# A change to a kernel

A Trainium2 kernel in raw Bass. Each change is traced through the code before it is run; then its result is given, and at the end why.

## The inputs

From the reference program:

~~~python
kernel_name = 'mk_gnn_resnorm_d1_gnn_r8_42d599'
_drawn_inputs = setup_inputs
def setup_inputs(seed: int=0):
    np.random.seed(seed)
    _w = jnp.asarray
    def _rec_inputs():
        import jax
        import jax.numpy as jnp
        _gk = jax.random.key(seed)
        x = -0.000202 + 1 * jax.random.normal(jax.random.fold_in(_gk, 1), (6250, 128), jnp.float32)
        src = jax.random.randint(jax.random.fold_in(_gk, 2), (100000,), 0, 6250, jnp.int32)
        dst = jnp.minimum((6250 * jax.random.uniform(jax.random.fold_in(_gk, 3), (100000,)) ** 2.0).astype(jnp.int32), 49999)
        _o = jnp.argsort(dst, stable=True)
        src = src[_o]
        dst = dst[_o]
        return (x, src, dst)
    x, src, dst = _rec_inputs()
    def _L0_gnn_setup():
        import jax, jax.numpy as jnp
        import numpy as np
        N_NODES = 6250
        N_EDGES = 100000
        NODE_DIM = 128
        HIDDEN = 256
        def _glorot(key, shape):
            fan_in, fan_out = (shape[0], shape[1])
            lim = np.sqrt(6.0 / (fan_in + fan_out)).astype(np.float32)
            return jax.random.uniform(key, shape, jnp.float32, -lim, lim)
        key = jax.random.key(seed)
        ks = jax.random.split(key, 12)
        node_features = jax.random.normal(ks[0], (N_NODES, NODE_DIM), jnp.float32)
        edge_index = jax.random.randint(ks[1], (2, N_EDGES), 0, N_NODES, jnp.int64)
        return {'node_features': node_features, 'edge_index': edge_index, 'Wm1': _glorot(ks[2], (2 * NODE_DIM, HIDDEN)), 'bm1': jnp.zeros((HIDDEN,), jnp.float32), 'Wm2': _glorot(ks[3], (HIDDEN, HIDDEN)), 'bm2': jnp.zeros((HIDDEN,), jnp.float32), 'Wm3': _glorot(ks[4], (HIDDEN, NODE_DIM)), 'bm3': jnp.zeros((NODE_DIM,), jnp.float32), 'Wn1': _glorot(ks[5], (2 * NODE_DIM, HIDDEN)), 'bn1': jnp.zeros((HIDDEN,), jnp.float32), 'Wn2': _glorot(ks[6], (HIDDEN, NODE_DIM)), 'bn2': jnp.zeros((NODE_DIM,), jnp.float32)}
    _L0_gnn_all = _L0_gnn_setup()
    _L0_gnn_in = {k: v for k, v in _L0_gnn_all.items() if k in ('Wm1', 'bm1', 'Wm2', 'bm2', 'Wm3', 'bm3', 'Wn1', 'bn1', 'Wn2', 'bn2')}
    del _L0_gnn_all
    return {'x': x, 'src': src, 'dst': dst, 'L0_gnn_Wm1': _L0_gnn_in['Wm1'], 'L0_gnn_bm1': _L0_gnn_in['bm1'], 'L0_gnn_Wm2': _L0_gnn_in['Wm2'], 'L0_gnn_bm2': _L0_gnn_in['bm2'], 'L0_gnn_Wm3': _L0_gnn_in['Wm3'], 'L0_gnn_bm3': _L0_gnn_in['bm3'], 'L0_gnn_Wn1': _L0_gnn_in['Wn1'], 'L0_gnn_bn1': _L0_gnn_in['bn1'], 'L0_gnn_Wn2': _L0_gnn_in['Wn2'], 'L0_gnn_bn2': _L0_gnn_in['bn2']}
def setup_inputs(seed=0):
    import zlib
    import numpy as np
    out = dict(_drawn_inputs(seed))
    spreads = {'L0_gnn_bm1': (0.0, 0.79),
     'L0_gnn_bm2': (0.0, 0.382),
     'L0_gnn_bm3': (0.0, 0.382),
     'L0_gnn_bn1': (0.0, 0.1),
     'L0_gnn_bn2': (0.0, 0.1)}
    factors = {}
    for name, (base, spread) in spreads.items():
        noise = np.random.default_rng([zlib.crc32(name.encode()), seed]).standard_normal(out[name].shape)
        drawn = base * np.exp(spread * noise) if base else spread * noise
        out[name] = jnp.asarray(drawn.astype(out[name].dtype))
    for name, factor in factors.items():
        out[name] = (out[name] * factor).astype(out[name].dtype)
    return out
~~~

## The kernel

This version passes the check below. Parts that the changes do not touch are left out, as marked.

~~~python
from contextlib import ExitStack
import numpy as np
import concourse.bass as bass
from concourse import mybir
F32 = mybir.dt.float32
F32R = mybir.dt.float32r
I32 = mybir.dt.int32
I16 = mybir.dt.int16
ALU = mybir.AluOpType
ACT = mybir.ActivationFunctionType
AX = mybir.AxisListType
P = 128
TB = 2
EB = TB * P
U = 4
R = 4
RB = 4
RC = 2
SPAN = 64
EPS = 1e-5
WHY = "worked out from nodes' numbers"
def gnn_layer(nc, x, src, dst, Wm1, bm1, Wm2, bm2, Wm3, bm3, Wn1, bn1, Wn2, bn2, out):
    N, D = x.shape
    (E,) = src.shape
    H = Wm1.shape[1]
    KH = H // P
    NW = -(-N // P)
    NLAST = N - (NW - 1) * P
    NB = -(-E // EB)
    NB = -(-NB // U) * U
    GR = 4
    BG = NB // GR
    NI = NB // U
    PAD_DST = NW * P - 1
    GW = 4
    NG = -(-NW // GW)
    HC = H + 2
    NFE = (NW * P - 1) // SPAN
    assert D == P and H == 2 * P and BG <= P and NI >= 3 and NW >= 4 and NW * P > N
    assert NW <= 64 and NFE < 128 and U == R and U % RB == 0 and U == 2 * RC
    a_table = nc.dram_tensor("a_table", [NW * P, H], F32, kind="Internal").ap()
    b_table = nc.dram_tensor("b_table", [(NW * P + SPAN) * 2, H], F32, kind="Internal").ap()
    rel_dram = nc.dram_tensor("rel_dram", [NB, EB], I16, kind="Internal").ap()
    mm_dram = nc.dram_tensor("mm_dram", [NB, 2], I32, kind="Internal").ap()
    with ExitStack() as ctx:
        def sb(name, shape, dt):
            return ctx.enter_context(nc.sbuf_tensor(name, shape, dt))
        def sem(name):
            return ctx.enter_context(nc.semaphore(name))
        f_x = sb("f_x", [P, NW, D], F32)
        agg = sb("agg", [P, NW * HC], F32)
        iota16 = sb("iota16", [P, TB, P], I16)
        node_half_i = sb("node_half_i", [P, NFE + 1], I32)
        node_half = sb("node_half", [P, NFE + 1], F32)
        first_node = sb("first_node", [P, NW], F32)
        src_idx = sb("src_idx", [P, NB * TB], I32)
        dst_col = sb("dst_col", [P, NB * TB], F32)
        words_sp = sb("words_sp", [1, NB], I32)
        words_act = sb("words_act", [1, NB + 8], I32)
        words_pe = sb("words_pe", [1, NB + 8], I32)
        words_dve = sb("words_dve", [1, NB + 8], I32)
        w2 = sb("w2", [P, 2, KH, H], F32R)
        b2_bc = sb("b2_bc", [P, TB, H], F32)
        b1_rows = sb("b1_rows", [2, 2 * H], F32R)
        b3_rows = sb("b3_rows", [2, D], F32R)
        bn2_rows = sb("bn2_rows", [2, D], F32R)
        w3 = sb("w3", [P, KH, D], F32)
        wn1 = sb("wn1", [P, 2, H], F32)
        wn2 = sb("wn2", [P, KH, D], F32)
        bn1_col = sb("bn1_col", [P, KH], F32)
        ones2 = sb("ones2", [2, P], F32R)
# ... lines 72 to 81 left out
        FAR = 2
        WORK = 16800
        work = sb("work", [P, WORK], F32)
        bank = [ctx.enter_context(nc.psum_tensor(f"bank{i}", [P, 512], F32)) for i in range(8)]
        SUM, SUM_MORE = 4, 5
# ... lines 87 to 89 left out
        class Carve:
            def __init__(self, region, limit):
                self.region, self.at, self.limit = region, 0, limit
            def __call__(self, *shape):
                cols = int(np.prod(shape))
                v = self.region[:, self.at:self.at + cols]
                self.at += cols
                assert self.at <= self.limit, self.at
                if len(shape) == 2:
                    return v.rearrange("p (a b) -> p a b", a=shape[0])
                if len(shape) == 3:
                    return v.rearrange("p (a b c) -> p a b c", a=shape[0], b=shape[1])
                if len(shape) == 4:
                    return v.rearrange("p (a b c d) -> p a b c d", a=shape[0], b=shape[1], c=shape[2])
                return v
        carve = Carve(a_edge[:, :, :].rearrange("p a h -> p (a h)"), R * TB * H)
        edges_in = carve(2 * GR * EB).bitcast(I32)
        carve = Carve(work, WORK)
        row_win = carve(2 * NB).bitcast(I32)
        row_in = carve(2 * NB).bitcast(I32)
        row_far = carve(NB + 2).bitcast(I32)
        row_more = carve(NB).bitcast(I32)
        row_flush = carve(NB).bitcast(I32)
        row_cross = carve(NB).bitcast(I32)
        edges_f = carve(2 * GR, EB)
        rel_win = carve(GR, EB)
        rel16 = carve(GR * EB // 2).bitcast(I16)
        rows_in = carve(H + 2 * D)
        rows_hi = carve(H + 2 * D)
        rows_lo = carve(H + 2 * D)
        minmax = carve(2 * GR)
        minmax_i = carve(2 * GR).bitcast(I32)
        first_win = carve(GR).bitcast(I32)
        first_of_win = carve(GR)
        w_stage = carve(4 * H)
# ... lines 125 to 127 left out
        carve = Carve(work, WORK)
# ... lines 129 to 148 left out
        s_lo = sem("s_bias_parts")
        s_split = sem("s_weights_split")
        s_ef = sem("s_edges_as_float")
        s_mm = sem("s_min_max")
        s_wi = sem("s_min_max_int")
        s_rel = sem("s_edges_relative")
        s_scr = sem("s_scratch_stored")
        s_row = sem("s_rows_loaded")
        s_rw = sem("s_words_made")
        s_et = sem("s_edges_transposed")
        s_ec = sem("s_edge_columns")
        s_x = [sem(f"s_x_loaded{g}") for g in range(NG)]
        s_xz = sem("s_last_x_zeroed")
        s_xt = sem("s_x_transposed")
        s_xh = sem("s_x_hi")
        s_xl = sem("s_x_lo")
        s_ab = sem("s_ab_product")
        s_ac = sem("s_a_copied")
        s_as = [sem(f"s_a_stored{k}") for k in range(2)]
# ... lines 168 to 186 left out
        s_seed = sem("s_b2_in_bank")
        s_h2h = sem("s_h2_hi")
        s_h2l = sem("s_h2_lo")
        s_oh = sem("s_onehot_made")
        s_ohm = sem("s_further_onehot_made")
        s_sg = sem("s_segments_summed")
        s_sgm = sem("s_further_segments_summed")
        s_add = sem("s_sums_added")
        s_fin = sem("s_sums_finished")
        s_fw = sem("s_final_weights_loaded")
        s_f1 = sem("s_count_clamped")
        s_f2 = sem("s_count_inverted")
        s_fm = sem("s_mean")
        s_fmt = sem("s_mean_transposed")
        s_fc = sem("s_features_copied")
        s_fcx = sem("s_final_x_copied")
        s_fr = sem("s_mask_row")
        s_fg = sem("s_message_product")
        s_fa = sem("s_message_copied")
# ... lines 206 to 216 left out
        def size(g):
            return min(GW, NW - g * GW) if 0 <= g < NG else 0
        def x_parts(g):
            return 1 if g < NG - 1 else 1 + (size(g) > 1)
        def pair(g, q):
            return 2 * g + q + 1
        def bodies(e, body):
            body(0)
            with nc.Fori(1, NI - 1, engines=bass.OrderedEngineSet([e.engine]), head_slot={e.engine: 0}) as i:
                body(i)
            body(NI - 1)
        def there(i, k):
            return not isinstance(i, int) or 0 <= U * i + k < NB
        def steps(i):
            return range(U + 3) if isinstance(i, int) and i == NI - 1 else range(U)
        def load_words(e, words, first, n, top):
            return nc.values_load_multi_w_load_instructions(
                words[0:1, bass.ds(first, n)], engines=[e.engine], min_val=0, max_val=top,
                skip_runtime_bounds_check_because=WHY)[1]
        def within(v, low, top):
            return nc.s_assert_within(v, low, top, skip_runtime_bounds_check_because=WHY)
        ACT_TOP = PAD_DST + 2**13 * NFE
        PE_TOP = NFE + 128 * (NW - 1)
        DVE_TOP = (NW - 1) + 64 + 128 * NFE + 2**14 * (NW - 1) + 2**20
        full = E // EB
        assert (GR - 1) * BG <= full
        loads = []
        for n in range(2):
            for g in range(GR):
                rows = min(full - g * BG, BG)
                if rows:
                    loads.append((n, g, 0, rows, EB))
            if E % EB:
                loads.append((n, GR - 1, rows, 1, E % EB))
        NPAIR = pair(NG - 1, (size(NG - 1) + 1) // 2 - 1)
        block = ctx.enter_context(nc.Block())
        @block.sync
        def _(sp):
            def load_x(g):
                n = size(g)
                whole = n if g < NG - 1 else n - 1
                if whole:
                    sp.dma_start(f_x[:, g * GW:g * GW + whole, :],
                                 x[g * GW * P:(g * GW + whole) * P, :].rearrange("(w p) d -> p w d", p=P)
                                 ).then_inc(s_x[g], 16)
                if whole < n:
                    sp.wait_ge(s_xz, 1)
                    sp.dma_start(f_x[0:NLAST, NW - 1, :], x[N - NLAST:N, :]).then_inc(s_x[g], 16)
            for g in range(2):
                load_x(g)
# ... lines 267 to 304 left out
            for k in range(2):
                sp.wait_ge(s_bs[k], 16 * ((NG + 1 - k) // 2))
            sp.wait_ge(s_rw, 10)
            def body(i):
                first = load_words(sp, words_sp, i * U, U, PAD_DST)
                for k in range(U):
                    if there(i, k - RB):
                        sp.wait_ge(s_ex, i * U + (k - RB + (2 if k % 2 == 0 else 1)))
                    if k % 2 == 0:
                        sp.dma_start(rel[:, k // 2, :].rearrange("p (b e) -> p b e", b=2),
                                     rel_dram[bass.ds(i * U + k, 2), :].partition_broadcast(P)
                                     ).then_inc(s_rc[k // 2], 16)
                    sp.dma_start(b_win[:, k % RB, :].bitcast(F32),
                                 b_table[bass.ds(first[k] * 2, P), :]).then_inc(s_bw[k % RB], 16)
# ... lines 319 to 329 left out
            for k in range(2):
                sp.wait_ge(s_fst[k], 16 * ((NG + 1 - k) // 2 + (k == last and size(NG - 1) > 1)))
        @block.gpsimd
        def _(pool):
            pool.memset(edges_in[:, (GR - 1) * EB:GR * EB], PAD_DST).then_inc(s_pad, 1)
            pool.memset(edges_in[:, (2 * GR - 1) * EB:2 * GR * EB], 0).then_inc(s_pad, 1)
            pool.memset(f_x[:, NW - 1, :], 0.0).then_inc(s_xz, 1)
            pool.memset(ident[:, :], 0.0).then_inc(s_zeros, 1)
            pool.wait_ge(s_zeros, 1)
# ... lines 339 to 348 left out
            pool.memset(zeros[:, :], 0.0).then_inc(s_const, 1)
            pool.memset(words_act[0:1, :], 0).then_inc(s_wz, 1)
            pool.memset(words_pe[0:1, :], 0).then_inc(s_wz, 1)
            pool.memset(words_dve[0:1, :], 0).then_inc(s_wz, 1)
            pool.memset(row_flush[0:1, :], 1).then_inc(s_wz, 1)
            pool.memset(row_far[0:1, :], 0).then_inc(s_const, 1)
            pool.wait_ge(s_edges, 16 * len(loads))
            pool.tensor_copy(edges_f[0:BG, :, :], edges_in[0:BG, :].rearrange("p (g e) -> p g e", g=2 * GR)
                             ).then_inc(s_ef, 1)
# ... lines 358 to 360 left out
            pool.wait_ge(s_ec, GR)
            pool.wait_ge(s_rw, 10)
            for b in range(NB):
                if b >= R:
# ... lines 365 to 371 left out
        def _(act):
# ... lines 373 to 384 left out
            for g in range(NG + 1):
# ... lines 386 to 396 left out
                for q in range((n + 1) // 2):
                    m = min(n - 2 * q, 2)
                    k = (g - 1) % 2
                    act.wait_ge(s_ab, pair(g - 1, q))
                    if g >= 3 and q == 0:
                        act.wait_ge(s_as[k], (g - 1) // 2 * 16)
                        act.wait_ge(s_bs[k], (g - 1) // 2 * 16)
                    act.copy(a_out[:, k, 2 * q:2 * q + m, :],
                             bank[2 + q][:, 0:m * H].rearrange("p (w h) -> p w h", h=H)).then_inc(s_ac, 1)
                    act.copy(b_out[:, k, 2 * q:2 * q + m, 0, :].bitcast(F32R),
                             bank[4 + q][:, 0:m * H].rearrange("p (w h) -> p w h", h=H)).then_inc(s_bh, 1)
            act.wait_ge(s_b2, 32)
            act.wait_ge(s_bits, 3)
            act.wait_ge(s_rw, 10)
            more = act.alloc_register("far_rows_act")
            act.reg_mov(more, 1)
            def load_far(word):
                with act.If(word > 2**13 - 1):
                    with act.Fori(1, within(word >> 13, 1, NFE) + 1) as j:
                        act.wait_ge(s_exf, more)
                        act.reg_add(more, more, 1)
                        node = within((word & (2**13 - 1)) + j * SPAN, 0, NW * P)
                        act.dma_start(b_far[:, :].bitcast(F32), b_table[bass.ds(node * 2, P), :]
                                      ).then_inc(s_bf, 16)
            def body(i):
                if isinstance(i, int) and i == 0:
                    load_far(load_words(act, words_act, 0, 1, ACT_TOP)[0])
                word = load_words(act, words_act, i * U + 1, U, ACT_TOP)
                for k in steps(i):
                    if there(i, k):
                        act.wait_ge(s_ex, i * U + (k + 1))
                        act.activation(h1[:, k % 2, 0, :], bank[k % 2][:, :], ACT.Relu).then_inc(s_h1h, 1)
                        if there(i, k - 2):
                            act.wait_ge(s_h2l, i * U + (k - 1))
                        act.copy(bank[2 + k % 2][:, :], b2_bc[:, :, :].rearrange("p t h -> p (t h)")
                                 ).then_inc(s_seed, 1)
                    if there(i, k - 1):
                        act.wait_ge(s_w2, i * U + k)
                        act.activation(h2_hi[:, (k - 1) % 2, :, 0:H],
                                       bank[2 + (k - 1) % 2][:, :].rearrange("p (t h) -> p t h", t=TB),
                                       ACT.Relu).then_inc(s_h2h, 1)
                    if there(i, k) and there(i, k + 1):
                        load_far(word[k])
            bodies(act, body)
            for g in range(NG + 4):
                n = size(g - 1)
                if n:
                    act.wait_ge(s_fg, g)
                    if g >= 3:
                        act.wait_ge(s_fh, g - 2)
                    act.copy(f_msg[:, (g - 1) % 2, 0:n * P], bank[4][:, 0:n * P]).then_inc(s_fa, 1)
                n = size(g)
# ... lines 449 to 469 left out
        def _(dve):
# ... lines 471 to 481 left out
            for to, a in ([(b1_rows[:, j * H:(j + 1) * H], slice(0, H)) for j in range(2)]
                          + [(b3_rows[:, :], slice(H, H + D))]
                          + [(bn2_rows[:, :], slice(H + D, H + 2 * D))]):
                dve.scalar_tensor_tensor(to, rows_lo[0:2, a], ident[0:2, 1:2], rows_hi[0:2, a],
                                         ALU.mult, ALU.add).then_inc(s_split, 1)
            dve.tensor_single_scalar(node_half_i[:, :], node_half_i[:, :], 1, ALU.arith_shift_right
                                     ).then_inc(s_half, 1)
            dve.wait_ge(s_half, 1)
            dve.tensor_copy(node_half[:, :], node_half_i[:, :]).then_inc(s_half, 1)
            def split_w2():
                dve.wait_ge(s_hi, 3)
                dve.tensor_tensor(w2[:, 1, :, :].rearrange("p k h -> p (k h)"), w_stage[:, 2 * H:4 * H],
                                  w2[:, 0, :, :].rearrange("p k h -> p (k h)").bitcast(F32), ALU.subtract
                                  ).then_inc(s_w2s, 1)
            def find_windows():
                dve.wait_ge(s_ef, 1)
                dst_f = edges_f[0:BG, 0:GR, :]
                for n, op in enumerate((ALU.min, ALU.max)):
                    dve.tensor_reduce(minmax[0:BG, n:2 * GR:2], dst_f, AX.X, op).then_inc(s_mm, 1)
                dve.wait_ge(s_mm, 2)
                dve.tensor_copy(minmax_i[0:BG, :], minmax[0:BG, :]).then_inc(s_wi, 1)
# ... lines 503 to 515 left out
            def make_words():
# ... lines 517 to 520 left out
                dve.tensor_single_scalar(row_win[0:1, :], row_in[0:1, :], 7, ALU.arith_shift_right
                                         ).then_inc(s_rw, 1)
                dve.tensor_copy(words_sp[0:1, :], lowest).then_inc(s_rw, 1)
                dve.tensor_tensor(far, highest, lowest, ALU.subtract).then_inc(s_rw, 1)
                dve.wait_ge(s_rw, 3)
                dve.tensor_single_scalar(far, far, 6, ALU.arith_shift_right).then_inc(s_rw, 1)
                dve.tensor_tensor(row_more[0:1, :], high_win, low_win, ALU.subtract).then_inc(s_rw, 1)
                dve.tensor_tensor(row_flush[0:1, 0:NB - 1], row_win[0:1, 2:2 * NB:2], row_win[0:1, 0:2 * NB - 2:2],
                                  ALU.not_equal).then_inc(s_rw, 1)
                dve.wait_ge(s_rw, 6)
                dve.scalar_tensor_tensor(words_act[0:1, 0:NB], far, float(2**13), lowest, ALU.mult, ALU.add
                                         ).then_inc(s_rw, 1)
                dve.scalar_tensor_tensor(words_pe[0:1, 3:3 + NB], row_more[0:1, :], 128.0, words_pe[0:1, 3:3 + NB],
                                         ALU.mult, ALU.add).then_inc(s_rw, 1)
                dve.scalar_tensor_tensor(words_dve[0:1, 3:3 + NB], row_more[0:1, :], float(2**14), low_win,
                                         ALU.mult, ALU.add).then_inc(s_rw, 1)
                dve.tensor_scalar(row_cross[0:1, :], row_more[0:1, :], 1.0, None, ALU.min).then_inc(s_wz, 1)
                dve.wait_ge(s_rw, 9)
                dve.wait_ge(s_wz, 5)
                dve.tensor_tensor(words_pe[0:1, 0:NB], words_pe[0:1, 0:NB], far, ALU.add).then_inc(s_wz, 1)
                dve.tensor_tensor(row_flush[0:1, :], row_flush[0:1, :], row_cross[0:1, :], ALU.max).then_inc(s_wz, 1)
                dve.scalar_tensor_tensor(words_dve[0:1, 2:2 + NB], row_cross[0:1, :], float(2**20),
                                         words_dve[0:1, 2:2 + NB], ALU.mult, ALU.add).then_inc(s_wz, 1)
                dve.wait_ge(s_wz, 8)
                dve.scalar_tensor_tensor(words_dve[0:1, 3:3 + NB], row_flush[0:1, :], 64.0,
                                         words_dve[0:1, 3:3 + NB], ALU.mult, ALU.add).then_inc(s_wz, 1)
                dve.wait_ge(s_wz, 9)
                dve.scalar_tensor_tensor(words_dve[0:1, 0:NB], row_far[0:1, 1:1 + NB], 128.0,
                                         words_dve[0:1, 0:NB], ALU.mult, ALU.add).then_inc(s_rw, 1)
            for g in range(NG + 1):
                if g == 1:
                    split_w2()
                if g == 2:
                    find_windows()
                if g == 8:
                    make_words()
                n = size(g)
                if n:
                    dve.wait_ge(s_xh, g + 1)
# ... lines 560 to 562 left out
                for q in range((n + 1) // 2):
                    m = min(n - 2 * q, 2)
                    dve.wait_ge(s_bh, pair(g - 1, q))
                    both = b_out[:, (g - 1) % 2, 2 * q:2 * q + m, :, :]
# ... lines 567 to 577 left out
            dve.wait_ge(s_zero, 1)
            dve.wait_ge(s_rw, 10)
            dve.wait_ge(s_bits, 3)
            dve.memset(bank[SUM][:, :], 0.0).then_inc(s_sz, 1)
# ... lines 582 to 589 left out
            def make_onehot_t(k):
                at = k % 2 * EB
                dve.tensor_scalar(onehot_t[:, k % 2, :], rel[:, k // 2 % RC, at:at + EB],
                                  node_half[:, 0:1], None, ALU.is_equal).then_inc(s_ot, 1)
            def make_far_onehot_t(k, j):
                dve.wait_ge(s_exf, far_t)
                dve.reg_add(far_t, far_t, 1)
                at = k % 2 * EB
                dve.tensor_scalar(onehot_t[:, FAR, :], rel[:, k // 2 % RC, at:at + EB],
                                  node_half[:, bass.ds(j, 1)], None, ALU.is_equal).then_inc(s_otf, 1)
            def far_onehots_t(k, word):
                with dve.Fori(1, within((word >> 7) & 127, 1, NFE) + 1) as j:
                    make_far_onehot_t(k, j)
            def make_onehot(slot, i, k, w, done):
                dve.scalar_tensor_tensor(
                    onehot[:, slot, :, :], iota16[:, :, :], first_node[:, bass.ds(w, 1)],
                    dst_col[:, bass.ds(i * (U * TB) + k * TB, TB)].unsqueeze(2).to_broadcast([P, TB, P]),
                    ALU.add, ALU.is_equal).then_inc(done, 1)
            def make_further_onehot(i, k, j):
                dve.reg_add(more, more, 1)
                make_onehot(FAR, i, k, j, s_ohm)
            def add_sums(b, w):
                dve.reg_add(added, added, 1)
                sums = agg[:, bass.ds(w * HC, HC)]
                return dve.tensor_tensor(sums, bank[b][:, 0:HC], sums, ALU.add).then_inc(s_add, 1)
            def finish_sums(i, k, word):
                w = word & 63
                further = (word >> 14) & 63
                dve.wait_ge(s_sg, i * U + (k + 1))
                add_sums(SUM, within(w, 0, NW - 1))
                dve.reg_mov(summed, added)
                with dve.If(further > 0):
                    dve.wait_ge(s_sgm, more)
                    add_sums(SUM_MORE, within(w + 1, 1, NW - 1))
                    with dve.If(further > 1):
                        with dve.Fori(2, within(further, 2, NW - 1) + 1) as j:
                            dve.wait_ge(s_add, added)
                            make_further_onehot(i, k, j)
                            dve.wait_ge(s_sgm, more)
                            add_sums(SUM_MORE, within(w + j, 1, NW - 1))
                dve.wait_ge(s_add, summed)
                dve.memset(bank[SUM][:, 0:HC], 0.0).then_inc(s_add, 1)
                dve.reg_add(added, added, 1)
                dve.wait_ge(s_add, added)
                dve.nop().then_inc(s_fin, 1)
            dve.reg_mov(added, 1)
            dve.nop().then_inc(s_add, 1)
            def body(i):
                words = load_words(dve, words_dve, i * U, len(steps(i)), DVE_TOP)
                if isinstance(i, int) and i == 0:
                    dve.wait_ge(s_rc[0], 16)
                    make_onehot_t(0)
                    word = load_words(dve, words_act, 0, 1, ACT_TOP)[0]
                    with dve.If(word > 2**13 - 1):
                        with dve.Fori(1, within(word >> 13, 1, NFE) + 1) as j:
                            make_far_onehot_t(0, j)
                for k in steps(i):
                    word = words[k]
                    if there(i, k) and there(i, k + 1):
                        if (k + 1) % 2 == 0:
                            dve.wait_ge(s_rc[(k + 1) // 2 % RC], (i + (k + 1) // U) * 16 + 16)
                        make_onehot_t(k + 1)
                    if there(i, k - 2):
                        dve.wait_ge(s_h2h, i * U + (k - 1))
                        dve.scalar_tensor_tensor(h2_lo[:, k % 2, :, :],
                                                 bank[2 + k % 2][:, :].rearrange("p (t h) -> p t h", t=TB),
                                                 0.0, h2_hi[:, k % 2, :, 0:H].bitcast(F32),
                                                 ALU.max, ALU.subtract).then_inc(s_h2l, 1)
                    if there(i, k):
                        dve.wait_ge(s_h1h, i * U + (k + 1))
                        dve.scalar_tensor_tensor(h1[:, k % 2, 1, :], bank[k % 2][:, :], 0.0,
                                                 h1[:, k % 2, 0, :].bitcast(F32), ALU.max, ALU.subtract
                                                 ).then_inc(s_h1l, 1)
                    if there(i, k - 3):
                        with dve.If((word & 64) > 0):
                            finish_sums(i, k - 3, word)
                    if there(i, k - 2):
                        make_onehot(k % 2, i, k - 2, 0, s_oh)
                        with dve.If(word > 2**20 - 1):
                            make_further_onehot(i, k - 2, 1)
                    if there(i, k) and there(i, k + 1):
                        with dve.If((word & (127 * 2**7)) > 0):
                            far_onehots_t(k + 1, word)
            bodies(dve, body)
            agg3 = agg[:, :].rearrange("p (w c) -> p w c", c=HC)
            def reciprocal_counts(g):
                n, k = size(g), g % 2
                dve.tensor_scalar(f_cnt[:, k, 0:n], agg3[:, g * GW:g * GW + n, H:H + 1]
                                  .rearrange("p w o -> p (w o)"), 1.0, None, ALU.max).then_inc(s_f1, 1)
                dve.wait_ge(s_f1, g + 1)
                dve.reciprocal(f_rec[:, k, 0:n], f_cnt[:, k, 0:n]).then_inc(s_f2, 1)
            def means(g):
                n, k = size(g), g % 2
                for j in range(n):
                    ins = dve.tensor_scalar(f_mean[:, k, j, :], agg[:, (g * GW + j) * HC:(g * GW + j + 1) * HC],
                                            f_rec[:, k, j:j + 1], None, ALU.mult)
                ins.then_inc(s_fm, 1)
            reciprocal_counts(0)
            dve.wait_ge(s_f2, 1)
            means(0)
            for g in range(NG + 5):
# ... lines 691 to 694 left out
                if n:
# ... lines 696 to 699 left out
                    dve.scalar_tensor_tensor(y.rearrange("p (w d) -> p w d", d=D),
                                             f_x[:, (g - 4) * GW:(g - 4) * GW + n, :], 2.0,
                                             bank[7][:, 0:n * D].rearrange("p (w d) -> p w d", d=D),
                                             ALU.mult, ALU.add).then_inc(s_fy, 1)
                    dve.wait_ge(s_fy, g - 3)
                    for j in range(n):
# ... lines 706 to 712 left out
                if n:
# ... lines 714 to 716 left out
                    dve.tensor_scalar(f_ve[:, k, 0:n], f_mv[:, k, 0:n, 1:2].rearrange("p w o -> p (w o)"),
                                      EPS, None, ALU.add).then_inc(s_fe, 1)
                n = size(g)
                if n:
# ... lines 721 to 738 left out
        def _(pe):
            pe.wait_ge(s_const, 8)
            for g in range(NG + 1):
# ... lines 742 to 754 left out
                for q in range((n + 1) // 2):
# ... lines 756 to 761 left out
                    for w in range(m):
                        v = slice((2 * q + w) * P, (2 * q + w + 1) * P)
                        for c in range(2):
                            for n_, (xp, a) in enumerate(((xh, 0), (xh, 1), (xl, 0))):
                                ins = pe.matmul(bank[2 + 2 * c + q][:, w * H:(w + 1) * H], xp[:, 1 - k, v],
                                                wab[:, a, c * H:(c + 1) * H],
                                                start=(c == 0 and w == 0 and n_ == 0), stop=(n_ == 2),
                                                skip_group_check=True)
                    ins.then_inc(s_ab, 1)
# ... lines 771 to 774 left out
            for n in range(2):
                for g in range(GR):
                    for t in range(TB):
                        rows = edges_f[0:BG, GR + g, :] if n == 0 else rel_win[0:BG, g, :]
                        ins = pe.transpose(bank[n * GR + g][:, t * BG:(t + 1) * BG], rows[:, t * P:(t + 1) * P],
                                           ident[0:BG, 0:BG])
                    ins.then_inc(s_et, 1)
            pe.wait_ge(s_ec, 2 * GR)
            pe.wait_ge(s_w2s, 1)
            for b in (2, 3, SUM):
                pe.matmul(bank[b][:, :], ones2[:, :], w2[0:2, 0, :, :].rearrange("p k h -> p (k h)"),
                          start=True, stop=True).then_inc(s_bits, 1)
            pe.wait_ge(s_rw, 10)
            far_e = pe.alloc_register("far_spans_pe")
            more = pe.alloc_register("further_windows_pe")
            far_b = pe.alloc_register("far_rows_pe")
            pe.reg_mov(far_e, 0)
            pe.reg_mov(far_b, 0)
            pe.reg_mov(more, 0)
            pe.nop().then_inc(s_exf, 1)
            def expand(rows, hot, k):
                for h in range(KH):
                    ins = pe.matmul(bank[k % 2][:, h * EB:(h + 1) * EB], rows[:, h * P:(h + 1) * P], hot,
                                    start=False, stop=True, skip_group_check=True)
                return ins
            def expand_far(k):
                pe.reg_add(far_e, far_e, 1)
                pe.wait_ge(s_otf, far_e)
                pe.reg_add(far_b, far_b, 16)
                pe.wait_ge(s_bf, far_b)
                expand(b_far[:, :], onehot_t[:, FAR, :], k).then_inc(s_exf, 1)
            def sum_segments(to, slot, k, start):
                for t in range(TB):
                    pe.matmul(to[:, 0:HC], onehot[:, slot, t, :], h2_hi[:, k % 2, t, :], start=(start and t == 0),
                              stop=False, skip_group_check=True)
                    ins = pe.matmul(to[:, 0:H], onehot[:, slot, t, :], h2_lo[:, k % 2, t, :], start=False,
                                    stop=(t == TB - 1), skip_group_check=True)
                return ins
            def sum_further(k):
                pe.reg_add(more, more, 1)
                pe.wait_ge(s_ohm, more)
                sum_segments(bank[SUM_MORE], FAR, k, True).then_inc(s_sgm, 1)
            def body(i):
                words = load_words(pe, words_pe, i * U, len(steps(i)), PE_TOP)
                for k in steps(i):
                    word = words[k]
                    if there(i, k):
                        for t in range(TB):
                            pe.wait_ge(s_g[k % R * TB + t], i * 16 + 16)
                            for h in range(KH):
                                ins = pe.matmul(bank[k % 2][:, h * EB + t * P:h * EB + (t + 1) * P],
                                                a_edge[:, k % R * TB + t, h * P:(h + 1) * P], ident[:, :],
                                                start=(t == 0 and h == 0), stop=False, is_transpose=True,
                                                skip_group_check=True)
                        ins.then_inc(s_ta, 1)
                        with pe.If(word > 0):
                            spans = word & 127
                            with pe.If(spans > 0):
                                with pe.Fori(1, within(spans, 1, NFE) + 1):
                                    expand_far(k)
                        pe.wait_ge(s_ot, i * U + (k + 1))
                        pe.wait_ge(s_bw[k % RB], i * (U // RB * 16) + (k // RB * 16 + 16))
                        expand(b_win[:, k % RB, :], onehot_t[:, k % 2, :], k).then_inc(s_ex, 1)
                    if there(i, k - 3):
                        pe.wait_ge(s_h2l, i * U + (k - 2))
                        pe.wait_ge(s_oh, i * U + (k - 2))
                        sum_segments(bank[SUM], (k - 3) % 2, k - 3, False).then_inc(s_sg, 1)
                        with pe.If(word > 127):
                            with pe.Fori(1, within(word >> 7, 1, NW - 1) + 1):
                                sum_further(k - 3)
                    if there(i, k - 1):
                        j = (k - 1) % 2
                        pe.wait_ge(s_seed, i * U + k)
                        pe.wait_ge(s_h1l, i * U + k)
                        for t in range(TB):
                            to = bank[2 + j][:, t * H:(t + 1) * H]
                            for a, b in ((0, 0), (0, 1), (1, 0)):
                                for h in range(KH):
                                    ins = pe.matmul(to, h1[:, j, a, h * EB + t * P:h * EB + (t + 1) * P],
                                                    w2[:, b, h, :], start=False, stop=(a == 1 and h == KH - 1),
                                                    skip_group_check=True)
                        ins.then_inc(s_w2, 1)
# ... lines 857 to 908 left out
_INS = ["x", "src", "dst"] + ["L0_gnn_" + n for n in
                              ("Wm1", "bm1", "Wm2", "bm2", "Wm3", "bm3", "Wn1", "bn1", "Wn2", "bn2")]
def kernel(**inputs):
# ... lines 912 to 916 left out
    for name in _INS:
        a = np.ascontiguousarray(inputs[name])
        arrays[f"in_{name}"] = a
        args.append(nc.dram_tensor(f"in_{name}", a.shape, mybir.dt.from_np(a.dtype), kind="ExternalInput").ap())
    shape = inputs["x"].shape
    args.append(nc.dram_tensor("out_0", shape, F32, kind="ExternalOutput").ap())
# ... lines 923 to 926 left out
~~~

## The check

Each version is built for the chip and then run in the instruction-level simulator with its race detector on. The run must end, and the outputs must be finite and agree with the reference within bounds. A version can fail by a data race, a semaphore race, a deadlock, NaN or inf, wrong values, a read of memory that it has not written, or a refusal by the build. The simulator fills memory that was never written with NaN and refuses most reads of bytes that still belong to an earlier tile.

## Change 1, to the kernel above

~~~diff
--- before.py
+++ after.py
@@ -59,6 +59,9 @@
         words_act = sb("words_act", [1, NB + 8], I32)
         words_pe = sb("words_pe", [1, NB + 8], I32)
         words_dve = sb("words_dve", [1, NB + 8], I32)
+        flags_act = sb("flags_act", [1, NI], I32)
+        flags_pe = sb("flags_pe", [1, NI + 1], I32)
+        flags_dve = sb("flags_dve", [1, NI + 1], I32)
         w2 = sb("w2", [P, 2, KH, H], F32R)
         b2_bc = sb("b2_bc", [P, TB, H], F32)
         b1_rows = sb("b1_rows", [2, 2 * H], F32R)
@@ -111,6 +114,8 @@
         row_more = carve(NB).bitcast(I32)
         row_flush = carve(NB).bitcast(I32)
         row_cross = carve(NB).bitcast(I32)
+        flag_pe = carve(NB + U).bitcast(I32)
+        flag_dve = carve(NB + U).bitcast(I32)
         edges_f = carve(2 * GR, EB)
         rel_win = carve(GR, EB)
         rel16 = carve(GR * EB // 2).bitcast(I16)
@@ -155,6 +160,7 @@
         s_scr = sem("s_scratch_stored")
         s_row = sem("s_rows_loaded")
         s_rw = sem("s_words_made")
+        s_fl = sem("s_flags_made")
         s_et = sem("s_edges_transposed")
         s_ec = sem("s_edge_columns")
         s_x = [sem(f"s_x_loaded{g}") for g in range(NG)]
@@ -193,6 +199,7 @@
         s_sgm = sem("s_further_segments_summed")
         s_add = sem("s_sums_added")
         s_fin = sem("s_sums_finished")
+        s_clr = sem("s_step_of_sums_done")
         s_fw = sem("s_final_weights_loaded")
         s_f1 = sem("s_count_clamped")
         s_f2 = sem("s_count_inverted")
@@ -235,6 +242,7 @@
                 skip_runtime_bounds_check_because=WHY)[1]
         def within(v, low, top):
             return nc.s_assert_within(v, low, top, skip_runtime_bounds_check_because=WHY)
+        FLAG_TOP = 2**U - 1
         ACT_TOP = PAD_DST + 2**13 * NFE
         PE_TOP = NFE + 128 * (NW - 1)
         DVE_TOP = (NW - 1) + 64 + 128 * NFE + 2**14 * (NW - 1) + 2**20
@@ -407,7 +415,7 @@
                              bank[4 + q][:, 0:m * H].rearrange("p (w h) -> p w h", h=H)).then_inc(s_bh, 1)
             act.wait_ge(s_b2, 32)
             act.wait_ge(s_bits, 3)
-            act.wait_ge(s_rw, 10)
+            act.wait_ge(s_fl, 4 + 2 * (U - 1))
             more = act.alloc_register("far_rows_act")
             act.reg_mov(more, 1)
             def load_far(word):
@@ -421,7 +429,7 @@
             def body(i):
                 if isinstance(i, int) and i == 0:
                     load_far(load_words(act, words_act, 0, 1, ACT_TOP)[0])
-                word = load_words(act, words_act, i * U + 1, U, ACT_TOP)
+                far = load_words(act, flags_act, i, 1, NFE)[0]
                 for k in steps(i):
                     if there(i, k):
                         act.wait_ge(s_ex, i * U + (k + 1))
@@ -436,7 +444,8 @@
                                        bank[2 + (k - 1) % 2][:, :].rearrange("p (t h) -> p t h", t=TB),
                                        ACT.Relu).then_inc(s_h2h, 1)
                     if there(i, k) and there(i, k + 1):
-                        load_far(word[k])
+                        with act.If(far > 0):
+                            load_far(load_words(act, words_act, i * U + (k + 1), 1, ACT_TOP)[0])
             bodies(act, body)
             for g in range(NG + 4):
                 n = size(g - 1)
@@ -547,6 +556,21 @@
                 dve.wait_ge(s_wz, 9)
                 dve.scalar_tensor_tensor(words_dve[0:1, 0:NB], row_far[0:1, 1:1 + NB], 128.0,
                                          words_dve[0:1, 0:NB], ALU.mult, ALU.add).then_inc(s_rw, 1)
+                dve.tensor_reduce(flags_act[0:1, :], row_far[0:1, 1:1 + NB].rearrange("p (b u) -> p b u", u=U), AX.X,
+                                  ALU.max).then_inc(s_fl, 1)
+                dve.tensor_scalar(flag_pe[0:1, :], words_pe[0:1, 0:NB + U], 1.0, None, ALU.min).then_inc(s_fl, 1)
+                dve.wait_ge(s_rw, 10)
+                dve.tensor_single_scalar(flag_dve[0:1, :], words_dve[0:1, 0:NB + U], 6, ALU.arith_shift_right
+                                         ).then_inc(s_fl, 1)
+                dve.wait_ge(s_fl, 3)
+                dve.tensor_scalar(flag_dve[0:1, :], flag_dve[0:1, :], 1.0, None, ALU.min).then_inc(s_fl, 1)
+                dve.wait_ge(s_fl, 4)
+                for k in range(U - 1, 0, -1):
+                    for flag, flags in ((flag_pe, flags_pe), (flag_dve, flags_dve)):
+                        higher = flag[0:1, k:NB + U:U] if k == U - 1 else flags[0:1, :]
+                        dve.scalar_tensor_tensor(flags[0:1, :], higher, 2.0, flag[0:1, k - 1:NB + U:U],
+                                                 ALU.mult, ALU.add).then_inc(s_fl, 1)
+                    dve.wait_ge(s_fl, 4 + 2 * (U - k))
             for g in range(NG + 1):
                 if g == 1:
                     split_w2()
@@ -635,7 +659,7 @@
             dve.reg_mov(added, 1)
             dve.nop().then_inc(s_add, 1)
             def body(i):
-                words = load_words(dve, words_dve, i * U, len(steps(i)), DVE_TOP)
+                flags = load_words(dve, flags_dve, i, -(-len(steps(i)) // U), FLAG_TOP)
                 if isinstance(i, int) and i == 0:
                     dve.wait_ge(s_rc[0], 16)
                     make_onehot_t(0)
@@ -644,12 +668,15 @@
                         with dve.Fori(1, within(word >> 13, 1, NFE) + 1) as j:
                             make_far_onehot_t(0, j)
                 for k in steps(i):
-                    word = words[k]
+                    flag = flags[k // U] & 2**(k % U)
                     if there(i, k) and there(i, k + 1):
                         if (k + 1) % 2 == 0:
                             dve.wait_ge(s_rc[(k + 1) // 2 % RC], (i + (k + 1) // U) * 16 + 16)
                         make_onehot_t(k + 1)
                     if there(i, k - 2):
+                        if there(i, k - 4):
+                            dve.wait_ge(s_sg, i * U + (k - 3))
+                        make_onehot(k % 2, i, k - 2, 0, s_oh)
                         dve.wait_ge(s_h2h, i * U + (k - 1))
                         dve.scalar_tensor_tensor(h2_lo[:, k % 2, :, :],
                                                  bank[2 + k % 2][:, :].rearrange("p (t h) -> p t h", t=TB),
@@ -660,16 +687,18 @@
                         dve.scalar_tensor_tensor(h1[:, k % 2, 1, :], bank[k % 2][:, :], 0.0,
                                                  h1[:, k % 2, 0, :].bitcast(F32), ALU.max, ALU.subtract
                                                  ).then_inc(s_h1l, 1)
-                    if there(i, k - 3):
-                        with dve.If((word & 64) > 0):
-                            finish_sums(i, k - 3, word)
-                    if there(i, k - 2):
-                        make_onehot(k % 2, i, k - 2, 0, s_oh)
-                        with dve.If(word > 2**20 - 1):
-                            make_further_onehot(i, k - 2, 1)
-                    if there(i, k) and there(i, k + 1):
-                        with dve.If((word & (127 * 2**7)) > 0):
-                            far_onehots_t(k + 1, word)
+                    with dve.If(flag > 0):
+                        word = load_words(dve, words_dve, i * U + k, 1, DVE_TOP)[0]
+                        if there(i, k - 3):
+                            with dve.If((word & 64) > 0):
+                                finish_sums(i, k - 3, word)
+                        if there(i, k - 2):
+                            with dve.If(word > 2**20 - 1):
+                                make_further_onehot(i, k - 2, 1)
+                        if there(i, k) and there(i, k + 1):
+                            with dve.If((word & (127 * 2**7)) > 0):
+                                far_onehots_t(k + 1, word)
+                    dve.nop().then_inc(s_clr, 1)
             bodies(dve, body)
             agg3 = agg[:, :].rearrange("p (w c) -> p w c", c=HC)
             def reciprocal_counts(g):
@@ -784,7 +813,7 @@
             for b in (2, 3, SUM):
                 pe.matmul(bank[b][:, :], ones2[:, :], w2[0:2, 0, :, :].rearrange("p k h -> p (k h)"),
                           start=True, stop=True).then_inc(s_bits, 1)
-            pe.wait_ge(s_rw, 10)
+            pe.wait_ge(s_fl, 4 + 2 * (U - 1))
             far_e = pe.alloc_register("far_spans_pe")
             more = pe.alloc_register("further_windows_pe")
             far_b = pe.alloc_register("far_rows_pe")
@@ -815,9 +844,9 @@
                 pe.wait_ge(s_ohm, more)
                 sum_segments(bank[SUM_MORE], FAR, k, True).then_inc(s_sgm, 1)
             def body(i):
-                words = load_words(pe, words_pe, i * U, len(steps(i)), PE_TOP)
+                flags = load_words(pe, flags_pe, i, -(-len(steps(i)) // U), FLAG_TOP)
                 for k in steps(i):
-                    word = words[k]
+                    flag = flags[k // U] & 2**(k % U)
                     if there(i, k):
                         for t in range(TB):
                             pe.wait_ge(s_g[k % R * TB + t], i * 16 + 16)
@@ -827,8 +856,8 @@
                                                 start=(t == 0 and h == 0), stop=False, is_transpose=True,
                                                 skip_group_check=True)
                         ins.then_inc(s_ta, 1)
-                        with pe.If(word > 0):
-                            spans = word & 127
+                        with pe.If(flag > 0):
+                            spans = load_words(pe, words_pe, i * U + k, 1, PE_TOP)[0] & 127
                             with pe.If(spans > 0):
                                 with pe.Fori(1, within(spans, 1, NFE) + 1):
                                     expand_far(k)
@@ -838,10 +867,13 @@
                     if there(i, k - 3):
                         pe.wait_ge(s_h2l, i * U + (k - 2))
                         pe.wait_ge(s_oh, i * U + (k - 2))
+                        pe.wait_ge(s_clr, i * U + k)
                         sum_segments(bank[SUM], (k - 3) % 2, k - 3, False).then_inc(s_sg, 1)
-                        with pe.If(word > 127):
-                            with pe.Fori(1, within(word >> 7, 1, NW - 1) + 1):
-                                sum_further(k - 3)
+                        with pe.If(flag > 0):
+                            word = load_words(pe, words_pe, i * U + k, 1, PE_TOP)[0]
+                            with pe.If(word > 127):
+                                with pe.Fori(1, within(word >> 7, 1, NW - 1) + 1):
+                                    sum_further(k - 3)
                     if there(i, k - 1):
                         j = (k - 1) % 2
                         pe.wait_ge(s_seed, i * U + k)
~~~

### Trace

1. Hunks in order:
   - Three new SBUF rows: `flags_act` [1, NI], `flags_pe` and `flags_dve` [1, NI + 1].
   - Two new carves in `work`, `flag_pe` and `flag_dve`, NB + U columns each.
   - New semaphores `s_fl` and `s_clr`, and `FLAG_TOP`.
   - ACT waits on `s_fl` in place of `s_rw`, and loads its word under a flag.
   - `make_words` builds the flags.
   - The DVE body moves `make_onehot` ahead of `h2_lo`, behind a wait on `s_sg`. It guards the rare work by flag and ends each step with a nop on `s_clr`.
   - PE waits on `s_fl`, guards its loads by flag, and waits on `s_clr` before writing `bank[SUM]`.

2. Sizes. N = 6250 gives NW = 49, NG = 13 and NFE = 6271 // 64 = 97. E = 100000 gives 391 blocks, rounded to NB = 392, so NI = 98. The words rows hold 400 entries and the new carves 396. `work` through `w_stage` adds up as 1568 + 394 + 1176 + 792 + 2048 + 1024 + 512 + 1536 + 24 + 1024 = 10098 of 16800 columns. Lines 125 to 127 are left out, so that total is not complete. The SBUF rows grow by about 1.2 KB.

3. Are the strided slices consistent? `flag[0:1, k:NB + U:U]` at k = 3 takes 3, 7, ..., 395, which is 99 entries. Starts 2, 1 and 0 also give 99, matching NI + 1. Horner's form gives f3·2 + f2, then ·2 + f1, then ·2 + f0, so bit k of entry i is the flag of step 4i + k, with 15 as maximum. `row_far[0:1, 1:1 + NB]` is 392 of 394 columns and splits into 98 by 4. Entry i covers blocks 4i + 1 to 4i + 4, which are exactly the blocks ACT loads at `i * U + (k + 1)`. The shapes agree.

4. Are the flag inputs finished and initialized? The last write to `words_pe` increments `s_wz`, and `wait_ge(s_wz, 8)` precedes the new code. `words_dve` has its last write at the tenth `s_rw` increment, and `wait_ge(s_rw, 10)` precedes the shift. Pool memsets cover all 400 entries and all of `row_far`. The assignment of `far` is in the left-out part of `make_words`. On `s_fl`, reduce, clamp and shift make 3, the second clamp makes 4, and three rounds of two make 10. Waits stand at 3, 4, 6, 8 and 10, so each in-place round reads finished data. That matters because the Trainium skill's VectorE page says DRAIN alone does not make a same-engine read-after-write safe.

5. Does a zero flag ever hide work? `words_dve` holds a low window of at most 48, then 64 for flush, 128·far, 2^14·further and 2^20 for crossing. Shifting by 6 removes only the window. The largest value is under 2^21, exact in fp32. `words_pe` is positive exactly when there is a far span or a further window. No work is lost. All operands are int32 at partition 0. Min with 1.0 and the shift already occur on int32, and the new max reduce runs along the free axis with values up to 97, which is legal for VectorE.

6. Could a scratch row be overwritten while the flags are made, now that `s_rw` 10 arrives earlier than the end of `make_words`? SP and Pool still wait for only 10.
   - Pool gathers into `a_edge`, a separate region aliased only by `edges_in`.
   - SP might write something carved from `work`, lines 129 to 148 being left out. It first waits for every `s_bs` store.
   - The stores of groups after 8 need DVE's low halves of `b_out`, produced in later trips of the same DVE loop, after its wait for `s_fl` 10.
   - ACT and PE wait for `s_fl` 10 themselves.

   The overwrite is excluded for the printed accesses.

7. Onehot slot reuse. DVE step K writes slot K % 2 for block K - 2, which last held block K - 4. PE reads that at its step K - 1 and raises `s_sg` to K - 3. The new `wait_ge(s_sg, i * U + (k - 3))` asks exactly that. At i = 0, steps 2 and 3 need no wait, since both slots are fresh. At i = 1, k = 0 asks for 1, which is block 0. At i = 97, k = 5 asks for 390, which is block 389, the previous user of slot 1. Numbers match.

8. Clearing `bank[SUM]`. Formerly `s_oh` followed `finish_sums`; now it does not. Can PE add block K - 3 before block K - 4 is read and cleared? That finish runs in DVE step K - 1, and the nop then makes `s_clr` = K. PE step K waits for `i * U + k` = K. A nop is only a sequencer instruction, and the PSUM page of the Trainium skill warns that it signals no completion. Here `finish_sums` ends with `dve.wait_ge(s_add, added)`, covering the adds and the memset, before the nop. The bank is therefore clear and idle. In the tail, step 6 at i = 97 asks for 394, and DVE step 5 has brought 388 + 6 = 394.

9. `SUM_MORE` and slot FAR. `make_further_onehot` still follows `finish_sums` within a step. The finish has waited for `s_sgm` and for its adds, and `row_flush` was maxed with crossing, so a crossing block is always finished. Order kept.

10. Can the new waits form a cycle? DVE step K needs PE's sum of step K - 1. That needs `s_h2l` and `s_oh` at K - 3 and `s_clr` at K - 1, all produced by the end of DVE step K - 2. Before it, PE expands block K - 1 from a onehot_t also made in DVE step K - 2. Several far spans in DVE step K - 1 wait for PE's `expand_far` in step K, which precedes the `s_clr` wait there. The `b_far` load comes from ACT step K - 1, needing `s_w2` from PE step K - 1. None of the edges followed here leads back to what waits on it, so they close no cycle.

11. Bounds and visibility of loads. The last trip reads flags 97 and 98 of 99, and words up to 388 + 6 = 394 of 400. ACT reads flag 97 of 98 and word 391 at most. `flags[k // U]` at k = 4 to 6 uses the second loaded flag, with bits 0 to 2. Words read on ACT and PE precede `s_fl` 10 through DVE's own waits on `s_rw` and `s_wz`. Block 0's far rows on ACT and DVE still come from the separate load at i = 0. Loads inside `If` add register uses on PE, but each value is short-lived; the allocator is not visible.

12. Weighing. The riskiest new access is PE's add into `bank[SUM]` after the onehot moved. It is closed by `pe.wait_ge(s_clr, i * U + k)` together with the `s_add` wait before the nop. The onehot overwrite is closed by the `s_sg` wait. What remains is the unseen end of the first carve and register allocation. The forecast is a pass.

Verdict before the run: it passes the check (chance of passing: 85 in 100).

### Result

The version passed the check. It also gave the right result on a Trainium2 chip.

## Why change 1 passed

A near version failed with a data race:

~~~text
PsumBankConflict: PSUM bank conflict (core 0): PE WRITE(bank4) and the earlier DVE READ(bank4) both use PSUM bank 4, partitions 0-31, and nothing orders them: the earlier instruction is DVE instruction #328 and engine PE is only synchronized with DVE instructions through #326.
Prior Instruction I-4890 : DVE TensorTensor out=[dt.float32@agg_set:R[DVE_tmp_4897][[12642, 128], [1, 258]]] in=[dt.float32@bank4_set:[[512, 128], [1, 258]], dt.float32@agg_set:R[DVE_tmp_4897][[12642, 128], [1, 258]]] op=AluOpType.add  update:S[s_sums_added]++1
[cut]
~~~

From that version to this one:

~~~diff
--- before.py
+++ after.py
@@ -200,4 +200,5 @@
         s_add = sem("s_sums_added")
         s_fin = sem("s_sums_finished")
+        s_clr = sem("s_step_of_sums_done")
         s_fw = sem("s_final_weights_loaded")
         s_f1 = sem("s_count_clamped")
@@ -698,4 +699,5 @@
                             with dve.If((word & (127 * 2**7)) > 0):
                                 far_onehots_t(k + 1, word)
+                    dve.nop().then_inc(s_clr, 1)
             bodies(dve, body)
             agg3 = agg[:, :].rearrange("p (w c) -> p w c", c=HC)
@@ -866,4 +868,5 @@
                         pe.wait_ge(s_h2l, i * U + (k - 2))
                         pe.wait_ge(s_oh, i * U + (k - 2))
+                        pe.wait_ge(s_clr, i * U + k)
                         sum_segments(bank[SUM], (k - 3) % 2, k - 3, False).then_inc(s_sg, 1)
                         with pe.If(flag > 0):
~~~

The riskiest place is `bank[SUM]`, which is bank 4. DVE's `finish_sums` reads it into `agg` and clears it, while PE adds the next block with `sum_segments(bank[SUM], ...)`. Before the change, `make_onehot` came after `finish_sums` on DVE, so PE's wait on `s_oh` also covered the read and the clear. The change moves `make_onehot` ahead of `finish_sums`, and `s_oh` no longer covers either.

The new pair closes the gap. Step K - 1 on DVE ends with `dve.nop().then_inc(s_clr, 1)`, and PE in step K runs `pe.wait_ge(s_clr, i * U + k)`, which is K, before its write. The nop alone would prove nothing, since the PSUM page says an increment on a nop is no completion signal. It counts because `finish_sums` ends with `dve.wait_ge(s_add, added)`, which holds the DVE sequencer until the adds and the memset have completed.

The near version lacks the semaphore, the nop and the wait. Its message names the pair: a PE write of bank 4 against the DVE TensorTensor add that reads bank 4 into `agg` and updates `s_sums_added`, with PE synchronized only through an earlier DVE instruction. The deciding rule, that two engines on one bank and quadrant must be ordered, stands in the PSUM page and in the message.

The trace in hindsight. The forecast was right. Step 8 decided it: it found the lost cover of `s_oh`, recounted `s_clr` (K after DVE step K - 1, and 394 at the last PE step) and named the `s_add` wait that gives the nop its meaning. The near version's message confirms that risk. Step 7's `s_sg` counts hold: 1 at i = 1, k = 0, and 390 at i = 97, k = 5. Steps 2, 4 and 6 rested partly on left-out lines: the rest of the `work` carve, the assignment of `far`, and possible writers into `work`. Step 11 left register allocation open. The pass settles that the build found the space and registers and that the checker saw no race in this run; the chip run gave the right result.

To carry over. When a producer is moved ahead of a PSUM read and clear on the same engine, check whether its semaphore was also what held TensorE off that bank. If a nop's increment replaces it, check that a wait on the completion of the read and clear, or an explicit drain, stands before the nop.
